# Pacing the static row gathers on the GpSimd queue in phase 2 by their landing semaphores, with a register that counts the variable tail

A Trainium2 kernel in raw Bass, reviewed for correctness before it was run.

## The reference

~~~python
import numpy as np
import jax
import jax.numpy as jnp
def _softmax(x, axis=-1):
    return jax.nn.softmax(x, axis=axis)
def _gelu(x):
    return jax.nn.gelu(x, approximate=True)
def _silu(x):
    return jax.nn.silu(x)
def _sigmoid(x):
    return jax.nn.sigmoid(x)
def _layernorm(x, axis=-1, eps=1e-05):
    m = jnp.mean(x, axis=axis, keepdims=True)
    v = jnp.var(x, axis=axis, keepdims=True)
    return (x - m) / jnp.sqrt(v + eps)
def _scatter_add(tgt, idx, src, axis=0):
    return tgt.at[idx].add(src)
def _segment_sum(src, seg, n):
    return jax.ops.segment_sum(src, seg, n)
kernel_name = 'mk_gnn_ffn_d1_gnn_r8_e13afb'
def setup_inputs(seed: int=0):
    np.random.seed(seed)
    _w = jnp.asarray
    def _rec_inputs():
        import jax
        import jax.numpy as jnp
        _gk = jax.random.key(seed)
        x = -0.0001126 + 1 * jax.random.normal(jax.random.fold_in(_gk, 1), (3750, 256), jnp.float32)
        _s = jax.random.randint(jax.random.fold_in(_gk, 2), (60000,), 0, 3750, jnp.int32)
        _d = jax.random.randint(jax.random.fold_in(_gk, 3), (60000,), 0, 3750, jnp.int32)
        _loop = jnp.arange(3750, dtype=jnp.int32)
        src = jnp.concatenate([_s, _d, _loop])
        dst = jnp.concatenate([_d, _s, _loop])
        _o = jnp.argsort(dst, stable=True)
        src = src[_o]
        dst = dst[_o]
        edge_type_8 = jax.random.randint(jax.random.fold_in(_gk, 12), (123750,), 0, 8, jnp.int32)
        return (x, src, dst, edge_type_8)
    x, src, dst, edge_type_8 = _rec_inputs()
    def _L0_gnn_setup():
        import jax, jax.numpy as jnp
        import numpy as np
        N_NODES = 3750
        N_EDGES = 60000
        IN_FEAT = 256
        OUT_FEAT = 256
        N_RELS = 8
        N_HEADS = 4
        HEAD_DIM = OUT_FEAT // N_HEADS
        LEAKY_SLOPE = 0.2
        key = jax.random.key(seed)
        ks = jax.random.split(key, 8)
        inputs = jax.random.normal(ks[0], (N_NODES, IN_FEAT), dtype=jnp.float32)
        conv_weights = jax.random.normal(ks[1], (N_RELS, N_HEADS, IN_FEAT, HEAD_DIM), dtype=jnp.float32) * (1.0 / np.sqrt(IN_FEAT))
        attn_l = jax.random.normal(ks[2], (N_RELS, N_HEADS, HEAD_DIM), dtype=jnp.float32) * 0.1
        attn_r = jax.random.normal(ks[3], (N_RELS, N_HEADS, HEAD_DIM), dtype=jnp.float32) * 0.1
        h_bias = jax.random.normal(ks[4], (OUT_FEAT,), dtype=jnp.float32) * 0.02
        edge_src = jax.random.randint(ks[5], (N_EDGES,), 0, N_NODES, dtype=jnp.int32)
        edge_dst = jax.random.randint(ks[6], (N_EDGES,), 0, N_NODES, dtype=jnp.int32)
        edge_type = jax.random.randint(ks[7], (N_EDGES,), 0, N_RELS, dtype=jnp.int32)
        return {'inputs': inputs, 'conv_weights': conv_weights, 'attn_l': attn_l, 'attn_r': attn_r, 'h_bias': h_bias, 'edge_src': edge_src, 'edge_dst': edge_dst, 'edge_type': edge_type}
    _L0_gnn_all = _L0_gnn_setup()
    _L0_gnn_in = {k: v for k, v in _L0_gnn_all.items() if k in ('conv_weights', 'attn_l', 'attn_r', 'h_bias')}
    del _L0_gnn_all
    def _L0_ffn_setup():
        import jax, jax.numpy as jnp
        import numpy as np
        B, T, D, H, E = (16, 512, 256, 512, 8)
        key = jax.random.key(seed)
        ks = jax.random.split(key, 5)
        x = jax.random.normal(ks[0], (B, T, D), dtype=jnp.float32)
        gate_w = jax.random.normal(ks[1], (D, E), dtype=jnp.float32) * 0.02
        gate_b = jnp.zeros((E,), dtype=jnp.float32)
        W1 = jax.random.normal(ks[2], (E, D, H), dtype=jnp.float32) * 0.02
        b1 = jnp.zeros((E, H), dtype=jnp.float32)
        W2 = jax.random.normal(ks[3], (E, H, D), dtype=jnp.float32) * 0.02
        b2 = jnp.zeros((E, D), dtype=jnp.float32)
        return {'x': x, 'gate_w': gate_w, 'gate_b': gate_b, 'W1': W1, 'b1': b1, 'W2': W2, 'b2': b2}
    _L0_ffn_all = _L0_ffn_setup()
    _L0_ffn_in = {k: v for k, v in _L0_ffn_all.items() if k in ('gate_w', 'gate_b', 'W1', 'b1', 'W2', 'b2')}
    del _L0_ffn_all
    return {'x': x, 'src': src, 'dst': dst, 'edge_type_8': edge_type_8, 'L0_gnn_conv_weights': _L0_gnn_in['conv_weights'], 'L0_gnn_attn_l': _L0_gnn_in['attn_l'], 'L0_gnn_attn_r': _L0_gnn_in['attn_r'], 'L0_gnn_h_bias': _L0_gnn_in['h_bias'], 'L0_ffn_gate_w': _L0_ffn_in['gate_w'], 'L0_ffn_gate_b': _L0_ffn_in['gate_b'], 'L0_ffn_W1': _L0_ffn_in['W1'], 'L0_ffn_b1': _L0_ffn_in['b1'], 'L0_ffn_W2': _L0_ffn_in['W2'], 'L0_ffn_b2': _L0_ffn_in['b2']}
def reference(x, src, dst, edge_type_8, L0_gnn_conv_weights, L0_gnn_attn_l, L0_gnn_attn_r, L0_gnn_h_bias, L0_ffn_gate_w, L0_ffn_gate_b, L0_ffn_W1, L0_ffn_b1, L0_ffn_W2, L0_ffn_b2):
    import jax
    import jax.numpy as jnp
    def _L0_gnn_ref(inputs, conv_weights, attn_l, attn_r, h_bias, edge_src, edge_dst, edge_type):
        import jax, jax.numpy as jnp
        import numpy as np
        N_NODES = 3750
        N_EDGES = 60000
        IN_FEAT = 256
        OUT_FEAT = 256
        N_RELS = 8
        N_HEADS = 4
        HEAD_DIM = OUT_FEAT // N_HEADS
        LEAKY_SLOPE = 0.2
        feat_all = jnp.einsum('ni,rhid->rnhd', inputs, conv_weights)
        feat_src_e = feat_all[edge_type, edge_src]
        feat_dst_e = feat_all[edge_type, edge_dst]
        el = jnp.sum(feat_src_e * attn_l[edge_type], axis=-1)
        er = jnp.sum(feat_dst_e * attn_r[edge_type], axis=-1)
        e = jax.nn.leaky_relu(el + er, negative_slope=LEAKY_SLOPE)
        m = jax.ops.segment_max(e, edge_dst, num_segments=N_NODES)
        ex = jnp.exp(e - m[edge_dst])
        denom = jax.ops.segment_sum(ex, edge_dst, num_segments=N_NODES)
        alpha = ex / denom[edge_dst]
        h = jax.ops.segment_sum(alpha[..., None] * feat_src_e, edge_dst, num_segments=N_NODES)
        h = h.reshape(N_NODES, OUT_FEAT) + h_bias
        return h
    def _L0_ffn_ref(x, gate_w, gate_b, W1, b1, W2, b2):
        import jax, jax.numpy as jnp
        import numpy as np
        B, T, D, H, E = (16, 512, 256, 512, 8)
        Bb, Tt, Dd = x.shape
        Ee = gate_w.shape[1]
        xf = x.reshape(-1, Dd)
        N = xf.shape[0]
        logits = xf @ gate_w + gate_b
        probs = jax.nn.softmax(logits, axis=-1)
        top2_vals, top2_idx = jax.lax.top_k(probs, 2)
        cw = jnp.zeros((N, Ee), dtype=xf.dtype).at[jnp.arange(N)[:, None], top2_idx].add(top2_vals)
        def step(acc, params):
            w1, bb1, w2, bb2, we = params
            h = jax.nn.gelu(xf @ w1 + bb1, approximate=False)
            y = h @ w2 + bb2
            return (acc + we[:, None] * y, None)
        out, _ = jax.lax.scan(step, jnp.zeros_like(xf), (W1, b1, W2, b2, cw.T))
        return out.reshape(Bb, Tt, Dd)
    x = x + _L0_gnn_ref(_layernorm(x, axis=-1), L0_gnn_conv_weights, L0_gnn_attn_l, L0_gnn_attn_r, L0_gnn_h_bias, src, dst, edge_type_8)
    x = x + _L0_ffn_ref(_layernorm(x, axis=-1)[None], L0_ffn_gate_w, L0_ffn_gate_b, L0_ffn_W1, L0_ffn_b1, L0_ffn_W2, L0_ffn_b2)[0]
    return x
_drawn_inputs = setup_inputs
def setup_inputs(seed=0):
    import zlib
    import numpy as np
    out = dict(_drawn_inputs(seed))
    spreads = {'L0_ffn_gate_b': (0.0, 0.432), 'L0_ffn_b1': (0.0, 0.8), 'L0_ffn_b2': (0.0, 0.323)}
    factors = {'L0_gnn_h_bias': 2.984, 'L0_ffn_W1': 2.937, 'L0_ffn_W2': 2.762}
    for name, (base, spread) in spreads.items():
        noise = np.random.default_rng([zlib.crc32(name.encode()), seed]).standard_normal(out[name].shape)
        drawn = base * np.exp(spread * noise) if base else spread * noise
        out[name] = jnp.asarray(drawn.astype(out[name].dtype))
    for name, factor in factors.items():
        out[name] = (out[name] * factor).astype(out[name].dtype)
    return out
~~~

## The kernel before

This version passed the check below.

Parts that the change does not touch are left out, as marked.

~~~python
from contextlib import ExitStack
import concourse.bass as bass
from concourse import mybir
ALU = mybir.AluOpType
ACT = mybir.ActivationFunctionType
F32 = mybir.dt.float32
I32 = mybir.dt.int32
U32 = mybir.dt.uint32
BF16 = mybir.dt.bfloat16
AX_X = mybir.AxisListType.X
P = 128
SLOTS = 8
STATIC = 5
PAIRED = 4
CHUNK = 64
BIN = 63
SEARCH = 198
MASKED = -1.0e30
EPS = 1e-5
SLOPE = 0.2
class Steps:
    def __init__(self, eng, sem, base=0):
# ... lines 23 to 26 left out
    def wait(self, back=0):
        if self.n - back > 0 or not isinstance(self.base, int):
            self.eng.wait_ge(self.sem, self.base + (self.n - back))
def bc(ap, axis, n):
# ... lines 31 to 48 left out
def rsqrt_column_steps(nc, st, y, v, h, t):
# ... lines 50 to 53 left out
    for _ in range(2):
# ... lines 55 to 61 left out
        st.wait()
def shift_steps(nc, st, out, block, diff, half, bits, width):
    src, bufs = block, (half, block, out)
    for i, by in enumerate((4, 2, 1)):
        n = width + by - 1
        dst = bufs[i][:, :, 0:n]
# ... lines 68 to 74 left out
def build(nc, x, src, dst, etype, conv, attn_l, attn_r, h_bias, gate_w, gate_b, W1, b1, W2, b2, out):
    N, D = x.shape
    E = src.shape[0]
    R, H, _, HD = conv.shape
    NE, _, HID = W1.shape
    KD, KH = D // P, HID // P
    HC = HD + 1
    AGG = H * HC
    ROW = AGG + H
    TN = 125
    T = N // TN
    J = N // TN
    EJ = E // TN
    W = -(-N // P)
    LAST = N - (W - 1) * P
    NF = E // SEARCH
    BW = CHUNK + SLOTS
    NB = E // SLOTS + 2
    NB += -NB % 16
    GN = NB * SLOTS + BW
    NBINS = BIN + 1
    assert TN * T == N and TN * EJ == E and EJ % SEARCH == 0 and D == H * HD and R * H == 32
    table = nc.dram_tensor("table", (N * R, ROW), F32).ap()
    node_tab = nc.dram_tensor("node_tab", (N, D + R * H), F32).ap()
    first_d = nc.dram_tensor("first_d", (NF,), F32).ap()
    edge_row = nc.dram_tensor("edge_row", (GN,), F32)
    blocks = nc.dram_tensor("blocks", (NB, BW), F32).ap()
    start_d = nc.dram_tensor("start_d", (N + 1,), F32).ap()
    ranked = nc.dram_tensor("ranked", (W * P, 4), I32).ap()
    nb_d = nc.dram_tensor("nb_d", (W, 2), I32).ap()
    ctx = ExitStack()
    def sem(name):
        return ctx.enter_context(nc.semaphore(name))
    with ctx:
        def sb(name, shape, dt=F32, stack=ctx):
            return stack.enter_context(nc.sbuf_tensor(name, shape, dt))
# ... lines 111 to 118 left out
def phase1(nc, sb, sem, env):
# ... lines 120 to 124 left out
    N, D, E, R, H, HD, KD, HC, AGG, ROW, TN, T, J, EJ, W, NF, BW, NB, GN, NBINS = (env[k] for k in (
        "N", "D", "E", "R", "H", "HD", "KD", "HC", "AGG", "ROW", "TN", "T", "J", "EJ", "W", "NF", "BW", "NB", "GN",
        "NBINS"))
    RH = R * H
    FEAT = R * D
    BANK = 512
    FB = FEAT // BANK
    RB = BANK // D
    GT = 10
    SPLIT = 8
    PAD = W * P - N
    JD = 16
    ctx = ExitStack()
    with ctx:
# ... lines 139 to 189 left out
        dchunk = wide[0:TN, 0:J * SEARCH].bitcast(I32).rearrange("p (j e) -> p j e", j=J)
        blk, half, diff = (wide[:, i * W * BW:(i + 1) * W * BW].rearrange("p (w k) -> p w k", w=W) for i in range(3))
        seek_a = t("seek_a", [TN, NF])
        signs = t("signs", [TN, J - JD])
# ... lines 194 to 199 left out
        feat_ps = [ctx.enter_context(nc.psum_tensor(f"feat_ps{b}", [P, BANK], F32)) for b in range(FB)]
        score_ps = ctx.enter_context(nc.psum_tensor("score_ps", [P, BANK], F32))
        tr_ps = [ctx.enter_context(nc.psum_tensor(f"tr_ps{i}", [P, BANK], F32)) for i in range(2)]
        off_ps = ctx.enter_context(nc.psum_tensor("off_ps", [P, BANK], F32))
# ... lines 204 to 225 left out
        def _(sp):
# ... lines 227 to 234 left out
            sp.dma_start(typ_sb[:], etype.rearrange("(p e) -> p e", **flat)).then_inc(et_in, 16)
            for i, a in enumerate((attn_l, attn_r)):
                sp.dma_start(attnb[:, i, :], a.rearrange("r h d -> (r h d)").partition_broadcast(P)).then_inc(attn_in, 16)
            sp.dma_start(hb[:], h_bias.partition_broadcast(TN)).then_inc(hb_in, 16)
# ... lines 239 to 304 left out
        def _(dve):
# ... lines 306 to 398 left out
            v.tensor_scalar(nb_i[:, 0:1], nb_i[:, 0:1], 3, None, ALU.logical_shift_right).then_inc(nb_ok, 1)
            for i, by in enumerate((4, 2, 1)):
                go(v.tensor_scalar(bit_i[:, i, :], rank_sb[:, :, 1], by, None, ALU.bitwise_and))
                go(v.tensor_scalar(bit_f[:, i, :], bit_i[:, i, :], 1.0 / by, None, ALU.mult))
            go(v.tensor_copy(deg_r[:], rank_sb[:, :, 2]))
            dve.wait_ge(blk_in, 16 * W)
            rows_f = half[:, :, 0:CHUNK]
            shift_steps(nc, st, rows_f, blk, diff, half, [bit_f[:, i, :] for i in range(3)], CHUNK)
            go(v.tensor_copy(idx_all[:], rows_f))
            low = blk[:, :, 0:CHUNK].bitcast(I32)
# ... lines 409 to 415 left out
        def _(act):
# ... lines 417 to 425 left out
            def transposed(i, par):
                act.wait_ge(tr_ok, i + 1)
                if not isinstance(i, int) or i >= 2:
                    act.wait_ge(score_ok, i - 1)
                a.copy(xnT[par][:], tr_ps[par][:, 0:KD * TN].rearrange("p (k n) -> p k n", k=KD)).then_inc(xnT_ok, 1)
            def evacuate(i, par, pair, ahead):
                if ahead > 1:
                    normalize(i + 2, par)
                if not isinstance(i, int) or i >= 2:
                    act.wait_ge(stored[par], 16 * pair)
                for b in range(FB):
# ... lines 437 to 470 left out
        def _(pe):
            m = nc.tensor
            def transposes(i, par):
                pe.wait_ge(xn_ok, i + 1)
                if not isinstance(i, int) or i >= 2:
                    pe.wait_ge(xnT_ok, i - 1)
                for k in range(KD):
# ... lines 478 to 480 left out
            def products(i, par, ahead=True):
                pe.wait_ge(xnT_ok, i + 1)
                for b in range(FB):
                    if b == FB // 2 and ahead:
                        transposes(i + 1, 1 - par)
                    if not isinstance(i, int) or i >= 1:
                        pe.wait_ge(feat_free[b], i)
                    for k in range(KD):
# ... lines 489 to 491 left out
            def node_scores(i, par):
                if not isinstance(i, int) or i >= 1:
                    pe.wait_ge(score_free, i)
                pe.wait_ge(wa_ok, 1)
# ... lines 496 to 498 left out
                last.then_inc(score_ok, 1)
            def tiles(lo, hi):
                with pe.Fori(lo, hi) as pair:
                    for par in range(2):
                        products(pair * 2 + par, par)
# ... lines 504 to 522 left out
def phase2(nc, sb, sem, env):
# ... lines 524 to 527 left out
    N, D, E, R, H, HD, HC, AGG, ROW, W, LAST, BW, NE, HID, KD, KH = (env[k] for k in (
        "N", "D", "E", "R", "H", "HD", "HC", "AGG", "ROW", "W", "LAST", "BW", "NE", "HID", "KD", "KH"))
    RH = R * H
    R1 = R + 1
    HALF = SLOTS // 2
    STEP = 2
    NS = STATIC * SLOTS
    BY_ACT = 7
    S1 = SLOTS + 1
    PAIRS = NE // 2
    assert PAIRED == 4 and STATIC == 5 and W % 2 == 0
    N_FRONT, N_EX, N_BEGIN, N_POST, N_GATE, N_MIX = 6, 6, 5, 16, 11, 1 + NE
    N_XFRONT, N_XEX, N_CHUNK = 7, 7, 25
    rows = [sb(f"rows{i}", [P, NS, ROW]) for i in range(2)]
    xrows = sb("xrows", [P, SLOTS, ROW])
    w1 = sb("w1", [P, NE, KD, HID])
# ... lines 544 to 547 left out
    gb = sb("gb", [P, NE])
    idx_st = [sb(f"idx_st{i}", [P, NS + 1], U32) for i in range(2)]
    idx_x = [sb(f"idx_x{i}", [P, CHUNK - NS], U32) for i in range(2)]
    xres = [sb(f"xres{i}", [P, D]) for i in range(2)]
    node_row = [sb(f"node_row{i}", [P, D + RH]) for i in range(2)]
# ... lines 553 to 555 left out
    er9 = [sb(f"er9{i}", [P, H, R1]) for i in range(2)]
    hot9 = sb("hot9", [P, NS, R1])
    er_hot = sb("er_hot", [P, NS, H, R1])
    score = sb("score", [P, NS, H])
    ebuf, diff, th, den, rden, ex = (sb(n, [P, H, NS]) for n in ("ebuf", "e_diff", "th", "den", "rden", "ex"))
    xebuf, xdiff, xth, xden, xrden, xex = (sb(n, [P, H, S1]) for n in ("xebuf", "xdiff", "xth", "xden", "xrden",
                                                                       "xex"))
# ... lines 563 to 573 left out
    tmp1 = sb("tmp1", [P, 1])
    z = sb("z", [P, D])
    zT = sb("zT", [P, KD, P])
    hT = [sb(f"hT{i}", [P, KH, P]) for i in range(2)]
    lg = sb("lg", [P, NE])
    mx8 = sb("mx8", [P, NE])
    ix8 = sb("ix8", [P, NE], U32)
    ixf = sb("ixf", [P, 2])
    nm = sb("nm", [P, 1])
    gth = sb("gth", [P, NE])
    gden = sb("gden", [P, NE])
    gp = sb("gp", [P, NE])
    gsum = sb("gsum", [P, 1])
    gmask = sb("gmask", [P, NE])
    cw = sb("cw", [P, NE])
    cwT = sb("cwT", [NE, P])
    coff = [sb(f"coff{i}", [P, 1]) for i in range(2)]
    xst = sb("xst", [P, 1])
    xst_i = sb("xst_i", [P, 1], I32)
    xblk = sb("xblk", [P, 1], U32)
    xbit_i = sb("xbit_i", [P, 3], I32)
    xbit = sb("xbit", [P, 3, 1])
    xraw = sb("xraw", [P, 1, BW])
    xhalf = sb("xhalf", [P, 1, BW])
    xby = sb("xby", [P, 1, BW])
    xidx_f = sb("xidx_f", [P, 1, CHUNK])
    xidx = sb("xidx", [P, CHUNK], U32)
    xlow = sb("xlow", [P, CHUNK], I32)
    xdeg = sb("xdeg", [P, 1])
    xmask = sb("xmask", [P, CHUNK])
    def bank(name):
        return env["ctx"].enter_context(nc.psum_tensor(name, [P, 512], F32))
    hid_ps = [bank(f"hid_ps{i}") for i in range(2)]
    y_ps = [bank(f"y_ps{i}") for i in range(2)]
    agg_ps, gate_ps, zt_ps = bank("agg_ps"), bank("gate_ps"), bank("zt_ps")
    b2_ps = zt_ps[:, 256:256 + D]
    cwt_ps = gate_ps[0:NE, 128:256]
    w_in, w_in2, const_in = sem("w_in"), sem("w_in2"), sem("const_in")
    const_ok = sem("const_ok")
    idx_staged = sem("idx_staged")
    xidx_staged = sem("xidx_staged")
    row_landed = [[sem(f"row_landed{i}_{k}") for k in range(PAIRED)] for i in range(2)]
    xrow_landed = sem("xrow_landed")
    last_ready = sem("last_ready")
    xrows_ready = sem("xrows_ready")
    cleared = sem("cleared")
    node_landed = [sem(f"node_landed{i}") for i in range(2)]
    diff_ok, th_ok, den_ok = sem("diff_ok"), sem("th_ok"), sem("den_ok")
    xdiff_ok, xth_ok, xden_ok = sem("xdiff_ok"), sem("xth_ok"), sem("xden_ok")
    act_weighed = sem("act_weighed")
    folded = sem("folded")
    agg_ok = sem("agg_ok")
    acc_ok = sem("acc_ok")
    xfolded = sem("xfolded")
    z_ok, ztr_ok, zT_ok = sem("z_ok"), sem("ztr_ok"), sem("zT_ok")
    logit_ok, gate_in, gth_ok, gden_ok, cw_ok, cwt_ok, cwT_ok, b2_ok = (sem(n) for n in (
        "logit_ok", "gate_in", "gth_ok", "gden_ok", "cw_ok", "cwt_ok", "cwT_ok", "b2_ok"))
    hid_ok, gelu_ok, w2_ok = sem("hid_ok"), sem("gelu_ok"), sem("w2_ok")
    out_ok, out_done = sem("out_ok"), [sem(f"out_done{i}") for i in range(2)]
    pool_passed, dve_passed = sem("pool_passed"), sem("dve_passed")
    clear_step = sem("clear_step")
    xblk_ok, xblk_in, xidx_ok = sem("xblk_ok"), sem("xblk_in"), sem("xidx_ok")
    (front_step, ex_step, begin_step, post_step, gate_step, mix_step, chunk_step, stage_step) = (
        sem(n) for n in ("front_step", "ex_step", "begin_step", "post_step", "gate_step", "mix_step",
                         "chunk_step", "stage_step"))
    xfront_step, xex_step = sem("xfront_step"), sem("xex_step")
    def after(eng, s, value):
        if not isinstance(value, int) or value > 0:
            eng.wait_ge(s, value)
    def windows(eng, window):
        for w in range(2):
            window(w, w, 0)
        with eng.Fori(1, W // 2) as j:
            for par in range(2):
                window(j * 2 + par, par, j)
    def within(w):
        return nc.s_assert_within(w, 2, W - 1, skip_runtime_bounds_check_because="the If around it bounds it")
    def next_window(eng, act_on, w, par, half):
        if isinstance(w, int) or par == 0:
            act_on(w + 1, 1 - par, half + par)
        else:
            with eng.If(w < W - 1):
                act_on(within(w + 1), 1 - par, half + par)
    def alone(eng, passed):
        eng.sem_inc(passed, 1)
    class Batches:
        def __init__(self, eng, name):
            self.eng = eng
            self.total = eng.alloc_register(f"{name}_total")
            eng.reg_mov(self.total, 0)
        def enter(self, w):
            more = self.eng.value_load(nb_row[0:1, bass.ds(w * 2, 1)], min_val=0, max_val=E // SLOTS + 1 - STATIC)
            return more + STATIC, (0 if isinstance(w, int) and w == 0 else self.eng.snap(self.total, min_val=0))
        def leave(self, w, nb, g):
            self.eng.reg_mov(self.total, (nb - STATIC) + g)
    def further_batches(eng, nb, batch, chunk):
        def chain(s, c, left):
            if s == SLOTS:
                return
            with eng.If(left > s):
                batch(s, c * SLOTS + s if not isinstance(c, int) else s, c)
                chain(s + 1, c, left)
        chain(STATIC, 0, nb)
        with eng.If(nb > SLOTS):
            with eng.Fori(1, (nb + (SLOTS - 1)) >> 3) as c:
                chunk(c)
                chain(0, c, nb - c * SLOTS)
    block = env["ctx"].enter_context(nc.Block())
    @block.sync
    def _(sp):
        w1_v = W1.rearrange("e (k p) n -> p e k n", p=P)
        w2_v = W2.rearrange("e (k p) n -> p e k n", p=P)
        for e in range(NE):
            sp.dma_start(w1[:, e], w1_v[:, e]).then_inc(w_in, 16)
            sp.dma_start(w2[:, e], w2_v[:, e]).then_inc(w_in2, 16)
        bt = Batches(sp, "sp")
        xuses = sp.alloc_register("xuses")
        uses = [sp.alloc_register(f"uses{i}") for i in range(2)]
        for reg in [xuses] + uses:
            sp.reg_mov(reg, 0)
        def relay(use, landed, degree, limits, slots, ready):
            sp.reg_add(use, use, 16 * HALF)
            for limit in limits:
                with sp.If(degree > limit):
                    sp.reg_add(use, use, 16 * slots)
            sp.wait_ge(landed, sp.snap(use, min_val=16 * HALF))
            sp.sem_inc(ready, 1)
        def degree_of(w):
            return sp.value_load(nb_row[0:1, bass.ds(w * 2 + 1, 1)], min_val=0, max_val=E)
        def last_static(w, par, half):
            relay(uses[par], row_landed[par][PAIRED - 1], degree_of(w), range(NS - 3 * HALF, NS, STEP), STEP,
                  last_ready)
        def window(w, par, half):
            nb, g = bt.enter(w)
            next_window(sp, last_static, w, par, half)
            degree = degree_of(w)
            def batch(s, i, c):
                relay(xuses, xrow_landed, degree, [i * SLOTS + HALF], HALF, xrows_ready)
            further_batches(sp, nb, batch, lambda c: None)
            bt.leave(w, nb, g)
        last_static(0, 0, 0)
        windows(sp, window)
    @block.gpsimd
    def _(pool):
        q = nc.gpsimd
        for i in range(2):
            q.memset(er9[i][:], MASKED).then_inc(const_ok, 1)
        bt = Batches(pool, "pool")
        chunks = pool.alloc_register("pool_chunks")
        pool.reg_mov(chunks, 0)
        def gather(buf, landed, idx, slots, col=0):
            for k in slots:
                q.indirect_dma_start(buf[:, k, :], None, table,
                                     bass.IndirectOffsetOnAxis(idx[:, col + k:col + k + 1], 0)
                                     ).then_inc(landed, 16)
        def scatter(v, par, n=P):
            pool.wait_ge(out_ok, v + 1)
            alone(pool, pool_passed)
            q.indirect_dma_start(out, bass.IndirectOffsetOnAxis(oid[par][0:n, :], 0), xo[par][0:n, :],
                                 None).then_inc(out_done[par], 16)
        def static_rows(w, par, half):
            degree = pool.value_load(nb_row[0:1, bass.ds(w * 2 + 1, 1)], min_val=0, max_val=E)
            pool.wait_ge(idx_staged, w + 1)
            after(pool, begin_step, (w - 1) * N_BEGIN)
            alone(pool, pool_passed)
            q.indirect_dma_start(node_row[par][:], None, node_tab,
                                 bass.IndirectOffsetOnAxis(idx_st[par][:, NS:NS + 1], 0)
                                 ).then_inc(node_landed[par], 16)
            for n, s in enumerate((1, 3, 2, 0)):
                if not isinstance(w, int) or w >= 2:
                    if s:
                        pool.wait_ge(folded, (w - 2) * 3 + (n + 1))
                    else:
                        pool.wait_ge(agg_ok, w - 1)
                    alone(pool, pool_passed)
                lo = s * SLOTS
                gather(rows[par], row_landed[par][s], idx_st[par], range(lo, lo + (HALF if s == 3 else SLOTS)))
            if isinstance(w, int):
                pool.wait_ge(cleared, 1)
            def more(lo):
                if lo < NS:
                    with pool.If(degree > lo):
                        gather(rows[par], row_landed[par][PAIRED - 1], idx_st[par], range(lo, lo + STEP))
                        more(lo + STEP)
            more(NS - 3 * HALF)
        def window(w, par, half):
            next_window(pool, static_rows, w, par, half)
            if not isinstance(w, int) or w >= 2:
                scatter(w - 2, par)
            nb, g = bt.enter(w)
            degree = pool.value_load(nb_row[0:1, bass.ds(w * 2 + 1, 1)], min_val=0, max_val=E)
            pool.wait_ge(xidx_staged, w + 1)
            alone(pool, pool_passed)
            def batch(s, i, c):
                pool.wait_ge(xfolded, g + (i - STATIC + 1))
                alone(pool, pool_passed)
                idx, lo = (idx_x[par], (s - STATIC) * SLOTS) if isinstance(c, int) else (xidx, s * SLOTS)
                gather(xrows, xrow_landed, idx, range(HALF), lo)
                with pool.If(degree > i * SLOTS + HALF):
                    gather(xrows, xrow_landed, idx, range(HALF, SLOTS), lo)
            def chunk(c):
                pool.reg_add(chunks, chunks, 1)
                n = pool.snap(chunks, min_val=1)
                pool.wait_ge(xblk_ok, n)
                alone(pool, pool_passed)
                q.indirect_dma_start(xraw[:, 0, :], None, blocks,
                                     bass.IndirectOffsetOnAxis(xblk[:], 0)).then_inc(xblk_in, 16)
                pool.wait_ge(xidx_ok, n)
            further_batches(pool, nb, batch, chunk)
            bt.leave(w, nb, g)
        static_rows(0, 0, 0)
        windows(pool, window)
        scatter(W - 2, 0)
        scatter(W - 1, 1, LAST)
        for i in range(2):
            pool.wait_ge(out_done[i], 16 * (W // 2))
    @block.vector
    def _(dve):
        v = nc.vector
        bt = Batches(dve, "dve")
        chunks = dve.alloc_register("dve_chunks")
        dve.reg_mov(chunks, 0)
        def begin(w, par, half):
            st = Steps(dve, begin_step, w * N_BEGIN)
            dve.wait_ge(node_landed[par], (half + 1) * 16)
            st.did(v.tensor_copy(er9[par][:, :, 0:R].rearrange("p h r -> p r h"),
                                 node_row[par][:, D:D + RH].rearrange("p (r h) -> p r h", r=R)))
            st.did(v.tensor_copy(xres[par][:], node_row[par][:, 0:D]))
            st.did(v.memset(coff[par][:], 0.0))
            st.did(v.tensor_copy(typ_cur[par][:], typ_all[:, bass.ds(w, 1), :].rearrange("p o k -> p (o k)")))
            st.did(v.tensor_scalar(valid[par][:], rank_sb[:, bass.ds(w, 1), 2], 0.0, None, ALU.is_gt))
            st.wait()
            assert st.n == N_BEGIN
        def scores(st, par, n, col, el, landed, out_e):
            hot, eh, sc = hot9[:, 0:n], er_hot[:, 0:n], score[:, 0:n]
            st.did(v.tensor_tensor(hot, bc(typ_cur[par][:, col], 2, R1), bc(slot_id[:, 0:R1], 1, n), ALU.is_equal))
            st.wait()
            st.did(v.tensor_tensor(eh, bc(er9[par][:], 1, n), bc(hot, 2, H), ALU.mult))
            st.wait()
            st.did(v.tensor_reduce(sc, eh, AX_X, ALU.add))
            st.wait()
            landed()
            st.did(v.tensor_tensor(sc, sc, el, ALU.add))
            st.wait()
            st.did(v.scalar_tensor_tensor(out=out_e.rearrange("p h k -> p k h"), in0=sc, scalar=SLOPE, in1=sc,
                                          op0=ALU.mult, op1=ALU.max))
            st.wait()
        def front(w, par, half):
            st = Steps(dve, front_step, w * N_FRONT)
            def landed():
                for s in range(PAIRED - 1):
                    dve.wait_ge(row_landed[par][s], (half + 1) * (16 * SLOTS))
                dve.wait_ge(last_ready, w + 1)
            scores(st, par, NS, slice(0, NS), rows[par][:, :, AGG:ROW], landed, ebuf[:])
            st.did(v.tensor_reduce(m_win[par][:], ebuf[:], AX_X, ALU.max))
            st.wait()
            v.tensor_tensor(diff[:], ebuf[:], bc(m_win[par][:], 2, NS), ALU.subtract).then_inc(diff_ok, 1)
            dve.wait_ge(diff_ok, w + 1)
            alone(dve, dve_passed)
            assert st.n == N_FRONT
        def exps(w):
            st = Steps(dve, ex_step, w * N_EX)
            dve.wait_ge(den_ok, w + 1)
            st.did(v.reciprocal(rden[:], den[:]))
            st.wait()
            st.did(v.tensor_scalar(ex[:], rden[:], 2.0, -1.0, ALU.mult, ALU.add))
            st.wait()
            return st
        def weighted(par, s, skip=0):
            lo, hi = s * SLOTS + skip, (s + 1) * SLOTS
            r = rows[par][:, lo:hi, 0:AGG].rearrange("p k (h c) -> p k h c", h=H)
            return v.tensor_tensor(r, r, bc(ex[:, :, lo:hi].rearrange("p h k -> p k h"), 3, HC), ALU.mult)
        def fold(par, s, t):
            a, b = (rows[par][:, i * SLOTS:(i + 1) * SLOTS, 0:AGG] for i in (s, t))
            return v.tensor_tensor(a, a, b, ALU.add)
        def weigh_all(w, par, st, gate, between):
            st.did(weighted(par, 0))
            for _ in range(2):
                next(gate, None)
            st.did(weighted(par, 1))
            degree = dve.value_load(nb_row[0:1, bass.ds(w * 2 + 1, 1)], min_val=0, max_val=E)
            for _ in range(3):
                next(gate, None)
            st.wait()
            alone(dve, dve_passed)
            with dve.If(degree > PAIRED * SLOTS):
                weighted(par, PAIRED)
                dve.drain()
                fold(par, 0, PAIRED)
                dve.drain()
            fold(par, 0, 1).then_inc(folded, 1)
            for _ in gate:
                pass
            st.did(weighted(par, 2))
            st.did(weighted(par, 3, BY_ACT))
            st.wait()
            dve.wait_ge(act_weighed, w + 1)
            fold(par, 2, 3).then_inc(folded, 1)
            between()
            dve.wait_ge(folded, w * 3 + 2)
            fold(par, 0, 2).then_inc(folded, 1)
            assert st.n == N_EX
        def take(w):
            dve.wait_ge(agg_ok, w + 1)
            v.tensor_copy(acc[:], agg_ps[:, 0:AGG].rearrange("p (h c) -> p h c", h=H)).then_inc(acc_ok, 1)
            dve.wait_ge(acc_ok, w + 1)
            alone(dve, dve_passed)
        def further(j, par, col):
            st = Steps(dve, xfront_step, j * N_XFRONT + 1)
            st.wait()
            scores(st, par, SLOTS, col, xrows[:, :, AGG:ROW], lambda: dve.wait_ge(xrows_ready, j + 1),
                   xebuf[:, :, 0:SLOTS])
            st.did(v.tensor_reduce(m_new[:], xebuf[:], AX_X, ALU.max))
            st.wait()
            v.tensor_tensor(xdiff[:], xebuf[:], bc(m_new[:], 2, S1), ALU.subtract).then_inc(xdiff_ok, 1)
            dve.wait_ge(xdiff_ok, j + 1)
            st.did(v.tensor_copy(xebuf[:, :, SLOTS], m_new[:]))
            assert st.n == N_XFRONT
            st = Steps(dve, xex_step, j * N_XEX + 1)
            dve.wait_ge(xden_ok, j + 1)
            st.did(v.reciprocal(xrden[:], xden[:]))
            st.wait()
            st.did(v.tensor_scalar(xex[:], xrden[:], 2.0, -1.0, ALU.mult, ALU.add))
            st.wait()
            r = xrows[:, :, 0:AGG].rearrange("p k (h c) -> p k h c", h=H)
            st.did(v.tensor_tensor(r, r, bc(xex[:, :, 0:SLOTS].rearrange("p h k -> p k h"), 3, HC), ALU.mult))
            st.wait()
            st.did(v.tensor_tensor(acc[:], acc[:], bc(xex[:, :, SLOTS], 2, HC), ALU.mult))
            for n in (4, 2, 1):
                st.did(v.tensor_tensor(xrows[:, 0:n, 0:AGG], xrows[:, 0:n, 0:AGG], xrows[:, n:2 * n, 0:AGG], ALU.add))
                st.wait()
            assert st.n == N_XEX
            v.tensor_tensor(acc[:], acc[:], xrows[:, 0, 0:AGG].rearrange("p (h c) -> p h c", h=H), ALU.add
                            ).then_inc(xfolded, 1)
            dve.wait_ge(xfolded, j + 2)
            alone(dve, dve_passed)
        def post(w, par, half):
            st = Steps(dve, post_step, w * N_POST)
            st.did(v.reciprocal(r4[:], acc[:, :, HD]))
# ... lines 913 to 915 left out
            st.wait()
            after(dve, out_done[par], half * 16)
            st.did(v.scalar_tensor_tensor(out=xo[par][:], in0=hn[:], scalar=valid[par][:, 0:1], in1=xres[par][:],
                                          op0=ALU.mult, op1=ALU.add))
            st.wait()
            st.did(v.bn_stats(st6[:], xo[par][:]))
            st.wait()
            alone(dve, dve_passed)
            st.did(v.bn_aggr(mv2[:], st6[:]))
            st.wait()
# ... lines 926 to 930 left out
        def gate_in_steps(u):
# ... lines 932 to 934 left out
            st.wait()
            alone(dve, dve_passed)
            st.did(v.max(mx8[:], lg[:]))
            st.wait()
            v.tensor_scalar(nm[:], mx8[:, 0:1], -0.5, None, ALU.mult).then_inc(gate_in, 1)
            alone(dve, dve_passed)
            st.did(v.max_index(ix8[:], mx8[:], lg[:]))
            st.wait()
# ... lines 943 to 985 left out
        def further_chunk(w, par):
            n = dve.snap(chunks, min_val=0)
            dve.reg_add(chunks, chunks, 1)
            st = Steps(dve, chunk_step, n * N_CHUNK)
            def go(ins):
# ... lines 991 to 997 left out
            dve.sem_inc(xblk_ok, 1)
            for i, by in enumerate((4, 2, 1)):
                go(v.tensor_scalar(xbit_i[:, i:i + 1], xst_i[:], by, None, ALU.bitwise_and))
            go(v.tensor_copy(xbit[:, :, 0], xbit_i[:]))
            for i, by in enumerate((4, 2)):
                go(v.tensor_scalar(xbit[:, i, :], xbit[:, i, :], 1.0 / by, None, ALU.mult))
            dve.wait_ge(xblk_in, n * 16 + 16)
# ... lines 1005 to 1013 left out
            dve.sem_inc(xidx_ok, 1)
        def window(w, par, half):
            u, upar = w - 1, 1 - par
            ffn = not isinstance(w, int) or w > 0
            if ffn:
                gate = gate_in_steps(u)
            st = exps(w)
            kept = {}
            def first_mix():
                kept["counts"] = bt.enter(w)
                if ffn:
                    kept["mix"] = mix_start(u, upar)
                    mix(u, upar, 0, kept["mix"])
            weigh_all(w, par, st, gate_out_steps(u, gate) if ffn else iter(()), first_mix)
            nb, g = kept["counts"]
            if ffn:
                xo_st = kept["mix"]
                mix(u, upar, 1, xo_st)
            next_window(dve, prepare, w, par, half)
            take(w)
            with dve.If(nb > STATIC):
# ... lines 1035 to 1037 left out
                with dve.Fori(STATIC, nb) as i:
                    with dve.If(6 < (SLOTS - 1) - (i & (SLOTS - 1))):
                        further_chunk(w, par)
                    further(i - STATIC + g, par, bass.ds((i & (SLOTS - 1)) * SLOTS, SLOTS))
            post(w, par, half)
            if ffn:
                mix(u, upar, 2, xo_st)
                mix(u, upar, 3, xo_st)
                finish(u, upar, xo_st)
            bt.leave(w, nb, g)
        def prepare(w, par, half):
            begin(w, par, half)
            front(w, par, half)
        for s in (xfront_step, xex_step):
            dve.sem_inc(s, 1)
        dve.sem_inc(xfolded, 1)
        v.memset(rows[0][:, NS - 3 * HALF:NS, :], 0.0).then_inc(clear_step, 1)
        v.memset(rows[1][:, NS - 3 * HALF:NS, :], 0.0).then_inc(clear_step, 1)
        v.memset(xrows[:, HALF:SLOTS, :], 0.0).then_inc(clear_step, 1)
        dve.wait_ge(clear_step, 3)
        dve.sem_inc(cleared, 1)
# ... lines 1059 to 1070 left out
    def _(act):
        a = nc.scalar
        def stage(w, par):
            a.copy(idx_st[par][:, 0:NS], idx_all[:, bass.ds(w, 1), 0:NS].rearrange("p o k -> p (o k)")
                   ).then_inc(stage_step, 1)
            act.wait_ge(stage_step, w + 1)
            a.copy(idx_st[par][:, NS:NS + 1],
                   rank_sb[:, bass.ds(w, 1), 0]).then_inc(idx_staged, 1)
        def xstage(w, par):
            a.copy(idx_x[par][:], idx_all[:, bass.ds(w, 1), NS:CHUNK].rearrange("p o k -> p (o k)")
                   ).then_inc(xidx_staged, 1)
        stage(0, 0)
# ... lines 1083 to 1091 left out
        def den_of(n, d, d_ok, t, t_ok, out, out_ok):
# ... lines 1093 to 1095 left out
            a.activation(out[:], t[:], ACT.Copy, bias=1.0, scale=-1.0).then_inc(out_ok, 1)
        def den_of_window(w, par, half):
            den_of(w, diff, diff_ok, th, th_ok, den, den_ok)
        def z_in(u):
# ... lines 1100 to 1106 left out
        def gelu(u, e, n=P):
            act.wait_ge(hid_ok, u * NE + e + 1)
            after(act, w2_ok, u * NE + e - 1)
            for m in range(KH):
                a.activation(hT[e % 2][:, m, 0:n], hid_ps[e % 2][:, m * P:m * P + n], ACT.Gelu,
                             bias=b1t[:, e, m:m + 1]).then_inc(gelu_ok, 1)
        def weigh(w, par, lo, hi):
            if lo == 0:
                act.wait_ge(ex_step, w * N_EX + 2)
            for k in range((PAIRED - 1) * SLOTS + lo, (PAIRED - 1) * SLOTS + hi):
                for h in range(H):
                    r = rows[par][:, k, h * HC:(h + 1) * HC]
                    last = a.activation(r, r, ACT.Copy, scale=ex[:, h, k:k + 1])
            if hi == BY_ACT:
                last.then_inc(act_weighed, 1)
        def cwt_in(u):
            act.wait_ge(cwt_ok, u + 1)
            a.copy(cwT[:], cwt_ps).then_inc(cwT_ok, 1)
        def window(w, par, half):
            ffn = not isinstance(w, int) or w > 0
            u = w - 1
            if ffn:
# ... lines 1129 to 1138 left out
                for e in range(4, 6):
                    gelu(u, e)
            else:
                weigh(w, par, 0, BY_ACT)
            nb, g = bt.enter(w)
            next_window(act, den_of_window, w, par, half)
            if isinstance(w, int):
                stage(w + 3, 1 - par)
            else:
                with act.If(w < W - 3):
                    stage(within(w + 3), 1 - par)
            with act.If(nb > STATIC):
                with act.Fori(STATIC, nb) as i:
                    den_of(i - STATIC + g, xdiff, xdiff_ok, xth, xth_ok, xden, xden_ok)
            if isinstance(w, int):
                xstage(w + 2, par)
            else:
                with act.If(w < W - 2):
                    xstage(within(w + 2), par)
# ... lines 1158 to 1173 left out
    def _(pe):
# ... lines 1175 to 1191 left out
        def second(u, p, n=P):
            if p >= 2:
                pe.wait_ge(mix_step, u * N_MIX + 2 * p - 1)
            elif not isinstance(u, int) or u > 0:
                pe.wait_ge(mix_step, (u - 1) * N_MIX + 2 * p + 7)
            for e in (2 * p, 2 * p + 1):
# ... lines 1198 to 1208 left out
        def sums(w, par):
            pe.wait_ge(folded, w * 3 + 3)
            for k in range(SLOTS):
                last = t.matmul(agg_ps[:, 0:AGG], ident[:], rows[par][:, k, 0:AGG], start=(k == 0),
                                stop=(k == SLOTS - 1))
            last.then_inc(agg_ok, 1)
        def window(w, par, half):
            ffn = not isinstance(w, int) or w > 0
            u = w - 1
            if ffn:
# ... lines 1219 to 1247 left out
_INS = ['x', 'src', 'dst', 'edge_type_8', 'L0_gnn_conv_weights', 'L0_gnn_attn_l', 'L0_gnn_attn_r', 'L0_gnn_h_bias',
        'L0_ffn_gate_w', 'L0_ffn_gate_b', 'L0_ffn_W1', 'L0_ffn_b1', 'L0_ffn_W2', 'L0_ffn_b2']
def kernel(**inputs):
# ... lines 1251 to 1256 left out
    for name in _INS:
        a = _np.ascontiguousarray(inputs[name])
        arrays[f"in_{name}_dram"] = a
        args.append(nc.dram_tensor(f"in_{name}_dram", a.shape, _mybir.dt.from_np(a.dtype), kind="ExternalInput").ap())
    args.append(nc.dram_tensor("out_dram", (3750, 256), _mybir.dt.float32, kind="ExternalOutput").ap())
# ... lines 1262 to 1265 left out
~~~

## The change

The static gathers of a window used to be queued in runs of up to eight indirect DMAs. They are now issued two at a time, and before each further pair the Pool engine waits until all but one of the gathers issued so far on the relevant `row_landed` semaphore are counted as landed. This keeps few gathers outstanding while one still overlaps the next issue. Two registers, `issued[par]`, count what the fixed part and the degree-dependent tail have added to `row_landed[par][3]`, which is meant to keep the thresholds right from window to window.

~~~diff
--- before.py
+++ after.py
@@ -720,8 +720,11 @@
             q.memset(er9[i][:], MASKED).then_inc(const_ok, 1)
         bt = Batches(pool, "pool")
         chunks = pool.alloc_register("pool_chunks")
         pool.reg_mov(chunks, 0)
+        issued = [pool.alloc_register(f"issued{i}") for i in range(2)]
+        for reg in issued:
+            pool.reg_mov(reg, 0)
         def gather(buf, landed, idx, slots, col=0):
             for k in slots:
                 q.indirect_dma_start(buf[:, k, :], None, table,
                                      bass.IndirectOffsetOnAxis(idx[:, col + k:col + k + 1], 0)
@@ -738,25 +741,40 @@
             alone(pool, pool_passed)
             q.indirect_dma_start(node_row[par][:], None, node_tab,
                                  bass.IndirectOffsetOnAxis(idx_st[par][:, NS:NS + 1], 0)
                                  ).then_inc(node_landed[par], 16)
-            for n, s in enumerate((1, 3, 2, 0)):
+            before = half * (16 * SLOTS)
+            tail = 0 if isinstance(w, int) else pool.snap(issued[par], min_val=16)
+            def landed_one(s, n):
+                pool.wait_ge(row_landed[par][s], (tail if s == PAIRED - 1 else before) + 16 * n)
+                alone(pool, pool_passed)
+            previous = None
+            for turn, s in enumerate((1, 3, 2, 0)):
                 if not isinstance(w, int) or w >= 2:
                     if s:
-                        pool.wait_ge(folded, (w - 2) * 3 + (n + 1))
+                        pool.wait_ge(folded, (w - 2) * 3 + (turn + 1))
                     else:
                         pool.wait_ge(agg_ok, w - 1)
                     alone(pool, pool_passed)
-                lo = s * SLOTS
-                gather(rows[par], row_landed[par][s], idx_st[par], range(lo, lo + (HALF if s == 3 else SLOTS)))
+                lo, n = s * SLOTS, HALF if s == PAIRED - 1 else SLOTS
+                for k in range(0, n, STEP):
+                    if k:
+                        landed_one(s, k - STEP + 1)
+                    elif previous is not None:
+                        landed_one(*previous)
+                    gather(rows[par], row_landed[par][s], idx_st[par], range(lo + k, lo + k + STEP))
+                previous = s, n - STEP + 1
             if isinstance(w, int):
                 pool.wait_ge(cleared, 1)
-            def more(lo):
+            pool.reg_add(issued[par], issued[par], 16 * HALF)
+            def more(lo, previous):
                 if lo < NS:
                     with pool.If(degree > lo):
+                        landed_one(*previous)
+                        pool.reg_add(issued[par], issued[par], 16 * STEP)
                         gather(rows[par], row_landed[par][PAIRED - 1], idx_st[par], range(lo, lo + STEP))
-                        more(lo + STEP)
-            more(NS - 3 * HALF)
+                        more(lo + STEP, (PAIRED - 1, lo - (PAIRED - 1) * SLOTS + 1))
+            more(NS - 3 * HALF, previous)
         def window(w, par, half):
             next_window(pool, static_rows, w, par, half)
             if not isinstance(w, int) or w >= 2:
                 scatter(w - 2, par)
~~~

## The check

The check is the build for the chip, then a run in the instruction-level simulator with its race detector on. The run must end, and the outputs must be finite and agree with the reference within bounds. The ways it can end:

A. it passes
B. a data race: two accesses to the same memory (SBUF, PSUM or DRAM) that nothing orders, a PSUM bank conflict among them
C. a semaphore race: a wait that different increments can meet, or an increment or clear that is not ordered with a wait and can change what the wait sees
D. deadlock or hang: instructions wait on each other for ever, whether the build finds the cycle, the simulator stops, or the run times out
E. NaN or inf turns up in an output or on the way
F. wrong values: finite, but they differ from the reference by more than the check allows
G. a read of memory that was never written or still holds another tile's data, or an access out of bounds
H. the build refuses the kernel: no space, an operand or instruction that the hardware rules do not allow, or a check of the builder such as low-precision accumulation
I. the chip stops the program with an error

## The review, before the run

**Counts for s = 0, 1, 2.** Each window of one parity adds 8 × 16 = 128, and `half` equals w // 2 on every call path: (0,0,0), (1,1,0), (2,0,1), then `half + par`. So `before = half * (16 * SLOTS)` is the value at which the window starts. Inside a run the waits are before + 16, + 48 and + 80, with 32, 64 and 96 issued. Between runs the wait is + 112 with 128 issued. Every threshold is already issued, so none can hang.

**Counts for s = 3.** The fixed part is 4 gathers (64) and each tail step adds 32. `issued[par]` follows both. `tail` is snapped before the additions. Tail waits are tail + 80 with 96 issued, then + 112 with 128, and so on. These are reachable.

**Window 2.** `next_window` calls `static_rows(2, 0, 1)` with a Python int, so `tail` is 0 although `issued[0]` is at least 64. The s = 3 waits there are met by window 0's landings. The throttle is lost for those s = 3 waits, but nothing hangs and no data depends on it.

**Data ordering.** Consumers are unchanged. DVE waits for `(half + 1) * (16 * SLOTS)`, and SP's `relay` waits for the whole tail count before `last_ready`. Buffer reuse is still held by `folded` and `agg_ok` before the first pair of each run. `cleared` still precedes the tail that writes slots 28 and up; the fixed s = 3 part writes only 24 to 27. Slot indices `lo + k` to `lo + k + STEP` cover the same slots once each. The arithmetic is untouched, so there is no route to NaN or wrong values.

**Progress.** Pool now blocks on its own DMAs, which wait for nothing else. `alone` only increments `pool_passed`, which no visible line waits on. The cost is two allocated registers and a snap in each dynamic instance, which is probably affordable.

**Least trusted: the thresholds in `landed_one`.** Take window 0, s = 1. Pool issues the gathers for slots 8 and 9, each with `.then_inc(landed, 16)` on the same `row_landed[0][1]`. At k = 2 it runs `landed_one(1, 1)`, which waits for 16 while 32 is outstanding.

Nothing orders those two gathers. They share a queue, but the Trainium skill's DMA page ("DMA: Bandwidth & Descriptors") says that DMAs on one queue are not ordered in completion. It also says that a semaphore shared by two in-flight DMAs can reach a multiple of 16 from a mixture of their increments. The value 16 can come from slot 8, from slot 9, or from parts of both. The next wait, 48 with 64 issued, can be met by any three of four. Every new wait has this shape: issued minus one.

As a throttle this is harmless on data, since nobody reads rows on the strength of it. A detector that requires a wait to be met by a determined set of increments still has cause to report it, whatever the wait protects.

The visible earlier waits on these DMA semaphores avoid the shape. `row_landed` is waited at full run totals, `out_done` and `node_landed` are split by parity, and `xblk_in` has one DMA in flight. Waiting for all k gathers, or giving alternate gathers their own semaphores, would keep that rule.

The remaining doubt is whether the detector treats indirect DMAs from one Pool queue as completing in order. If it does, the waits are determinate and the version passes.

A 0.28, B 0.03, C 0.60, D 0.03, E 0.01, F 0.01, G 0.01, H 0.02, I 0.01

Forecast: C

## The result

The version failed with a semaphore race.

~~~text
SemaphoreRace: Pool (I-2567) waits for semaphore $164 row_landed0_1 >= 16, which can be met by Pool (I-2562) (incremented it to 16) and also by Pool (I-2565) (incremented it to 32): on hardware the wait may pass after either.
~~~

## The repair

A later version passed the same check. Against the failing version:

~~~diff
--- before.py
+++ after.py
@@ -606,19 +606,19 @@
     hid_ps = [bank(f"hid_ps{i}") for i in range(2)]
     y_ps = [bank(f"y_ps{i}") for i in range(2)]
     agg_ps, gate_ps, zt_ps = bank("agg_ps"), bank("gate_ps"), bank("zt_ps")
     b2_ps = zt_ps[:, 256:256 + D]
     cwt_ps = gate_ps[0:NE, 128:256]
     w_in, w_in2, const_in = sem("w_in"), sem("w_in2"), sem("const_in")
     const_ok = sem("const_ok")
     idx_staged = sem("idx_staged")
     xidx_staged = sem("xidx_staged")
-    row_landed = [[sem(f"row_landed{i}_{k}") for k in range(PAIRED)] for i in range(2)]
+    row_landed = [[[sem(f"row_landed{i}_{k}_{lane}") for lane in range(2)] for k in range(PAIRED)] for i in range(2)]
     xrow_landed = sem("xrow_landed")
     last_ready = sem("last_ready")
     xrows_ready = sem("xrows_ready")
     cleared = sem("cleared")
     node_landed = [sem(f"node_landed{i}") for i in range(2)]
     diff_ok, th_ok, den_ok = sem("diff_ok"), sem("th_ok"), sem("den_ok")
     xdiff_ok, xth_ok, xden_ok = sem("xdiff_ok"), sem("xth_ok"), sem("xden_ok")
     act_weighed = sem("act_weighed")
     folded = sem("folded")
@@ -686,35 +686,37 @@
         for e in range(NE):
             sp.dma_start(w1[:, e], w1_v[:, e]).then_inc(w_in, 16)
             sp.dma_start(w2[:, e], w2_v[:, e]).then_inc(w_in2, 16)
         bt = Batches(sp, "sp")
         xuses = sp.alloc_register("xuses")
         uses = [sp.alloc_register(f"uses{i}") for i in range(2)]
         for reg in [xuses] + uses:
             sp.reg_mov(reg, 0)
         def relay(use, landed, degree, limits, slots, ready):
-            sp.reg_add(use, use, 16 * HALF)
+            sp.reg_add(use, use, 16 * HALF // len(landed))
             for limit in limits:
                 with sp.If(degree > limit):
-                    sp.reg_add(use, use, 16 * slots)
-            sp.wait_ge(landed, sp.snap(use, min_val=16 * HALF))
+                    sp.reg_add(use, use, 16 * slots // len(landed))
+            due = sp.snap(use, min_val=8 * HALF)
+            for lane in landed:
+                sp.wait_ge(lane, due)
             sp.sem_inc(ready, 1)
         def degree_of(w):
             return sp.value_load(nb_row[0:1, bass.ds(w * 2 + 1, 1)], min_val=0, max_val=E)
         def last_static(w, par, half):
             relay(uses[par], row_landed[par][PAIRED - 1], degree_of(w), range(NS - 3 * HALF, NS, STEP), STEP,
                   last_ready)
         def window(w, par, half):
             nb, g = bt.enter(w)
             next_window(sp, last_static, w, par, half)
             degree = degree_of(w)
             def batch(s, i, c):
-                relay(xuses, xrow_landed, degree, [i * SLOTS + HALF], HALF, xrows_ready)
+                relay(xuses, [xrow_landed], degree, [i * SLOTS + HALF], HALF, xrows_ready)
             further_batches(sp, nb, batch, lambda c: None)
             bt.leave(w, nb, g)
         last_static(0, 0, 0)
         windows(sp, window)
     @block.gpsimd
     def _(pool):
         q = nc.gpsimd
         for i in range(2):
             q.memset(er9[i][:], MASKED).then_inc(const_ok, 1)
@@ -736,50 +738,48 @@
                                  None).then_inc(out_done[par], 16)
         def static_rows(w, par, half):
             degree = pool.value_load(nb_row[0:1, bass.ds(w * 2 + 1, 1)], min_val=0, max_val=E)
             pool.wait_ge(idx_staged, w + 1)
             after(pool, begin_step, (w - 1) * N_BEGIN)
             alone(pool, pool_passed)
             q.indirect_dma_start(node_row[par][:], None, node_tab,
                                  bass.IndirectOffsetOnAxis(idx_st[par][:, NS:NS + 1], 0)
                                  ).then_inc(node_landed[par], 16)
-            before = half * (16 * SLOTS)
             tail = 0 if isinstance(w, int) else pool.snap(issued[par], min_val=16)
-            def landed_one(s, n):
-                pool.wait_ge(row_landed[par][s], (tail if s == PAIRED - 1 else before) + 16 * n)
-                alone(pool, pool_passed)
-            previous = None
+            def two(s, k, wait):
+                for lane in range(2):
+                    if wait is not None:
+                        pool.wait_ge(row_landed[par][wait[0]][lane],
+                                     (tail if wait[0] == PAIRED - 1 else half * (8 * SLOTS)) + 16 * wait[1])
+                        alone(pool, pool_passed)
+                    gather(rows[par], row_landed[par][s][lane], idx_st[par], [s * SLOTS + k + lane])
+            wait = None
             for turn, s in enumerate((1, 3, 2, 0)):
                 if not isinstance(w, int) or w >= 2:
                     if s:
                         pool.wait_ge(folded, (w - 2) * 3 + (turn + 1))
                     else:
                         pool.wait_ge(agg_ok, w - 1)
                     alone(pool, pool_passed)
-                lo, n = s * SLOTS, HALF if s == PAIRED - 1 else SLOTS
-                for k in range(0, n, STEP):
-                    if k:
-                        landed_one(s, k - STEP + 1)
-                    elif previous is not None:
-                        landed_one(*previous)
-                    gather(rows[par], row_landed[par][s], idx_st[par], range(lo + k, lo + k + STEP))
-                previous = s, n - STEP + 1
+                n = HALF if s == PAIRED - 1 else SLOTS
+                for k in range(0, n, 2):
+                    two(s, k, wait)
+                    wait = s, k // 2 + 1
             if isinstance(w, int):
                 pool.wait_ge(cleared, 1)
-            pool.reg_add(issued[par], issued[par], 16 * HALF)
-            def more(lo, previous):
-                if lo < NS:
-                    with pool.If(degree > lo):
-                        landed_one(*previous)
-                        pool.reg_add(issued[par], issued[par], 16 * STEP)
-                        gather(rows[par], row_landed[par][PAIRED - 1], idx_st[par], range(lo, lo + STEP))
-                        more(lo + STEP, (PAIRED - 1, lo - (PAIRED - 1) * SLOTS + 1))
-            more(NS - 3 * HALF, previous)
+            pool.reg_add(issued[par], issued[par], 8 * HALF)
+            def more(k, wait):
+                if k < 2 * SLOTS:
+                    with pool.If(degree > (PAIRED - 1) * SLOTS + k):
+                        pool.reg_add(issued[par], issued[par], 16)
+                        two(PAIRED - 1, k, wait)
+                        more(k + 2, (PAIRED - 1, k // 2 + 1))
+            more(HALF, wait)
         def window(w, par, half):
             next_window(pool, static_rows, w, par, half)
             if not isinstance(w, int) or w >= 2:
                 scatter(w - 2, par)
             nb, g = bt.enter(w)
             degree = pool.value_load(nb_row[0:1, bass.ds(w * 2 + 1, 1)], min_val=0, max_val=E)
             pool.wait_ge(xidx_staged, w + 1)
             alone(pool, pool_passed)
             def batch(s, i, c):
@@ -834,19 +834,20 @@
             st.did(v.tensor_tensor(sc, sc, el, ALU.add))
             st.wait()
             st.did(v.scalar_tensor_tensor(out=out_e.rearrange("p h k -> p k h"), in0=sc, scalar=SLOPE, in1=sc,
                                           op0=ALU.mult, op1=ALU.max))
             st.wait()
         def front(w, par, half):
             st = Steps(dve, front_step, w * N_FRONT)
             def landed():
                 for s in range(PAIRED - 1):
-                    dve.wait_ge(row_landed[par][s], (half + 1) * (16 * SLOTS))
+                    for lane in range(2):
+                        dve.wait_ge(row_landed[par][s][lane], (half + 1) * (8 * SLOTS))
                 dve.wait_ge(last_ready, w + 1)
             scores(st, par, NS, slice(0, NS), rows[par][:, :, AGG:ROW], landed, ebuf[:])
             st.did(v.tensor_reduce(m_win[par][:], ebuf[:], AX_X, ALU.max))
             st.wait()
             v.tensor_tensor(diff[:], ebuf[:], bc(m_win[par][:], 2, NS), ALU.subtract).then_inc(diff_ok, 1)
             dve.wait_ge(diff_ok, w + 1)
             alone(dve, dve_passed)
             assert st.n == N_FRONT
         def exps(w):
~~~

## Why

**The fault.** The failing version puts two gathers in flight on one semaphore and then waits by value for one of them to land. In `static_rows(0, 0, 0)` the first run is s = 1. At k = 0, `gather(rows[par], row_landed[par][s], idx_st[par], range(lo + k, lo + k + STEP))` issues the gathers for slots 8 and 9, and each carries `.then_inc(landed, 16)` on `row_landed[0][1]`.

At k = 2, `landed_one(s, k - STEP + 1)` is `landed_one(1, 1)`. With `before` = 0 it waits for 0 + 16, while 32 has been issued.

This is the wait in the message. The values 16 and 32 are the first two increments of `row_landed0_1`, so they belong to slots 8 and 9. Later even windows start at 128 or more, so only window 0 waits for 16 there.

Nothing orders the completion of the two gathers. Either may land first, and either brings the semaphore to 16. The detector reports exactly this: the wait can be met by I-2562 and also by I-2565.

Apart from those of window 2 for s = 3, the other new waits have the same shape, for example at 48 with 64 issued, 80 with 96 and 112 with 128, counted from the window's start. The tool named only the first. Window 2 takes `tail = 0` for s = 3, so its early waits there are already met by window 0.

**The repair.** `row_landed` gains an inner list of two lanes, and slot k + lane of each pair increments only its own lane. In `two(s, k, wait)`, each lane's wait comes just before that lane's next gather.

The wait value is `16 * wait[1]` with `wait = s, k // 2 + 1`, added to a per-lane base. For s = 1 in window 0, lane 0 has 16 issued when the wait is for 16, then 32 for 32, up to 64 for 64. Apart from the s = 3 waits of window 2, each threshold equals everything issued on that lane, so one definite set of increments can meet it.

This cures the ambiguity and does not merely hide it. Two gathers still overlap, and outside those waits of window 2 a passed wait now means that the lane's previous gather has landed. The run with it passed.

**Lines that follow from the split.** Each lane gets half of the increments, so every count is halved:
- DVE's `(half + 1) * (8 * SLOTS)`, now waited on both lanes;
- `16 * HALF // len(landed)` and `16 * slots // len(landed)` in `relay`;
- `8 * HALF` and `16` added to `issued[par]`.

They are needed for correct totals but do not themselves remove the race. `[xrow_landed]` only fits the new signature, and its increments and waits are unchanged. Restating `more` in terms of k gives the same slots: 28 to 39, under the same degree limits.

The line `tail = 0 if isinstance(w, int) else pool.snap(issued[par], min_val=16)` is unchanged and passed. The early s = 3 waits of window 2 therefore still do not pace anything.

**Not settled.** The runs do not show whether the detector would have reported every later wait of the old shape. Waiting for all issued gathers on a single semaphore per run should also give determinate waits; that is not run. What the pacing was worth in time is not shown either.

## On a chip

The wait would be unreliable on a chip: the Trainium skill's page "DMA: Bandwidth & Descriptors" says that a wait on a semaphore shared by two DMAs in flight can pass before the earlier one has fully landed. From the code, the harm here would be looser pacing and not wrong data, because DVE's `front` and SP's `relay` wait for full totals before any row is used. No chip run is shown.

## The review in hindsight

The review was right. The deciding step was to take window 0, s = 1 and put the wait beside the issue count: "which waits for 16 while 32 is outstanding". It then asked what orders the two gathers and found nothing. It also separated harm to data from what the detector demands: "harmless on data, since nobody reads rows on the strength of it". Its suggestion of "giving alternate gathers their own semaphores" is the shape of the repair that passed.

Two statements went too far. "Every new wait has this shape: issued minus one" conflicts with its own remark that window 2 takes `tail` as 0.

"The s = 3 waits there are met by window 0's landings" holds for the fixed part, where the waits are 16 and 48 against at least 64. The second tail wait of window 2 is for 80, and it is covered by window 0 alone only if window 0 issued at least one tail step. `more` makes that depend on `degree`, and the visible lines do not settle the order of the degrees. Neither point touches the forecast.

## What to carry to other kernels

When a change adds throttling waits on DMA semaphores, write the wait value beside the count already issued at that point. If the wait is below the issued count and the outstanding DMAs share the semaphore, check whether more than one increment can meet it; sharing a queue does not order their completions. Give each in-flight slot its own semaphore and wait for everything issued on it. The detector here objected even though no data use visibly depended on the wait.
